# A change to a kernel

A Trainium2 kernel in raw Bass. Each change is traced through the code before it is run; then its result is given, and at the end why.

## The inputs

From the reference program:

~~~python
kernel_name = 'mk_adj_preln_d4_adj_r2_f394b6'
~~~

The reference program's inputs, by name, type and shape:

~~~text
x: float32 [32, 256, 128]
adj: int32 [32, 256, 256]
L0_gnn_W_msg: float32 [128, 128]
L0_gnn_W_upd: float32 [128, 128]
L0_gnn_bias: float32 [128]
L1_gnn_W: float32 [128, 128]
L1_gnn_b: float32 [128]
L1_gnn_a: float32 [64, 1]
L2_gnn_W1: float32 [64, 128]
L2_gnn_b1: float32 [64]
L2_gnn_g1: float32 [64]
L2_gnn_be1: float32 [64]
L2_gnn_W2: float32 [1, 64]
L2_gnn_b2: float32 [1]
L2_gnn_Wg: float32 [128, 128]
L2_gnn_bg: float32 [128]
L2_gnn_gg: float32 [128]
L2_gnn_beg: float32 [128]
L2_gnn_Wt: float32 [128, 256]
L2_gnn_bt: float32 [128]
~~~

## The kernel

This version passes the check below. Parts that the changes do not touch are left out, as marked.

~~~python
from contextlib import ExitStack
import concourse.bass as bass
from concourse import mybir
F32 = mybir.dt.float32
BF16 = mybir.dt.bfloat16
I32 = mybir.dt.int32
U32 = mybir.dt.uint32
ALU = mybir.AluOpType
ACT = mybir.ActivationFunctionType
AX_X = mybir.AxisListType.X
P = 128
B = 32
N = 256
F = 128
T = N // P
HEADS = 4
HD = F // HEADS
MID = 64
HALF = N // 2
GROUPS = 4
ROWS = P // GROUPS
STEPS = ROWS // 2
CHUNK = GROUPS * T * HALF
WRAP = N + HALF
RING = 4
PAIR_BANKS = 4
# ... lines 27 to 40 stand in the diff
def sweep(eng, depth, body):
    first = depth + 2 + depth % 2
    for n in range(first):
        body(n, n % 2)
    with eng.Fori(first // 2, B // 2) as pair:
        body(pair * 2, 0)
# ... lines 47 to 62 stand in the diff
        def sem(name):
            return ctx.enter_context(nc.semaphore(name))
        XR = sb("XR", [P, B * N])
        MN = sb("MN", [P, B * T * N], BF16)
        HT3 = sb("HT3", [P, B * WRAP])
        YG = sb("YG", [P, B * N])
        H = sb("H", [P, 2, T, F])
# ... lines 70 to 75 stand in the diff
        ZU = D[:, 1, 1, 0:2 * T * F].rearrange("p (s n) -> p s n", s=2)
        PR = D[:, 0:2, :, :]
        PTA = D[:, 2:4, :, :]
        V = L[:, 0, 0:2 * T * HEADS * (HD + 1)].rearrange("p (s t h d) -> p s t h d", s=2, t=T, h=HEADS)
        TMP = L[:, 1, 0:N]
        EI = L[:, 1, N:N + 2 * T * HEADS].rearrange("p (s t h) -> p s t h", s=2, t=T)
        WJ = YG[:, 0:HEADS * P].rearrange("p (h i) -> p h i", h=HEADS)
        WV = YG[:, 1024:1024 + F + HEADS]
        BV = YG[0:1, 1280:1280 + F + HEADS]
        WM = YG[:, 2048:2048 + 2 * F].rearrange("p (h d) -> p h d", d=HD)
        W01 = YG[:, 2304:2304 + 2 * F]
        B0 = YG[:, 2560:2560 + F]
        WL1 = WV[:, 0:F]
        BL1 = YG[:, 2816:2816 + F]
# ... lines 90 to 110 stand in the diff
        MV = sb("MV", [P, 4])
        small = sb("small", [P, 64])
# ... lines 113 to 124 stand in the diff
        VP = sb("VP", [P, 2 * ROWS])
        WGT = sb("WGT", [P, F])
        WTT = sb("WTT", [P, 2, F])
        BTR = sb("BTR", [1, F])
        PSUM = ctx.enter_context(nc.psum_tensor("PSUM", [P, 4096], F32))
        PW = [PSUM[:, i * 1024:(i + 1) * 1024] for i in range(PAIR_BANKS)]
        PS = [PSUM[:, i * 512:(i + 1) * 512] for i in (6, 7)]
        B1, G1, BE1, W2C, B2C = (PC[:, i:i + 1] for i in range(5))
        BG, GG, BEG = (PC[:, i:i + 1] for i in range(5, 8))
        SCALE1, SHIFT1, C0, SC0 = (PC[:, i:i + 1] for i in range(8, 12))
        SCALEY, SHIFTY = PC[:, 12:13], PC[:, 13:14]
        SLIN = PC[:, 14:15]
# ... lines 137 to 141 left out
        x_loaded = [sem(f"x_loaded{i}") for i in range(X_LOADS)]
        par_loaded = sem("par_loaded")
        adj_loaded = [sem(f"adj_loaded{i}") for i in range(2)]
        const_made = sem("const_made")
        prep_pe = sem("prep_pe")
        prep_v = sem("prep_v")
        vchain = sem("vchain")
        vstep = sem("vstep")
        astep = sem("astep")
        pstep = sem("pstep")
        ln_ready = sem("ln_ready")
        sd_ready = sem("sd_ready")
        sd_root = sem("sd_root")
        names = ["h", "t", "ht"]
        R = {}
        for lay in ("0", "1", "2", "3"):
            for nme in names:
                R[nme + lay] = sem(f"{nme}_ready{lay}")
        z0 = sem("z0_ready"); zm0 = sem("zm0_ready"); zu0 = sem("zu0_ready"); a01_ready = sem("a01_ready")
        agg0 = sem("agg0_ready"); deg0 = sem("deg0"); rdeg0 = sem("rdeg0"); o0 = sem("o0"); xr0 = sem("xr0"); st0 = sem("st0")
        ve1 = sem("ve1_ready"); v1 = sem("v1_ready"); ej1 = sem("ej1_ready"); ei1 = sem("ei1_ready"); zmask1 = sem("zmask1"); zl1 = sem("zl1"); mx1 = sem("mx1")
# ... lines 163 to 170 stand in the diff
        norm_b = sem("norm_b"); tr_b = sem("tr_b"); trc_b = sem("trc_b"); h_b = sem("h_b"); yt_b = sem("yt_b"); ytc_b = sem("ytc_b")
        yg_b = sem("yg_b"); ygs_b = sem("ygs_b"); by_b = sem("by_b")
        bn_y = sem("bn_y"); yl1 = sem("yl1"); yl2 = sem("yl2"); hx = sem("hx"); o2 = sem("o2"); xr2 = sem("xr2"); st2 = sem("st2")
# ... lines 174 to 180 stand in the diff
            (B0[:, :], bias0.rearrange("(a f) -> a f", a=1).broadcast_to([P, F])),
            (BL1[:, :], b_l1.rearrange("(a f) -> a f", a=1).broadcast_to([P, F])),
            (AB[:, :], a_l1.rearrange("d a -> a d").broadcast_to([P, 2 * HD])),
            (W1N[:, :], w1), (WGN[:, :], wg), (WTN[:, :], wt),
# ... lines 185 to 189 left out
        for half in range(2):
            rows = slice(half * MID, (half + 1) * MID)
# ... lines 192 to 196 left out
        def _(sp):
            per = B // X_LOADS
            for i in range(X_LOADS):
                src = x[i * per:(i + 1) * per].rearrange("b (t p) f -> p (b t) f", p=P)
                dst = XR[:, i * per * N:(i + 1) * per * N].rearrange("p (g f) -> p g f", f=F)
                sp.dma_start(dst, src).then_inc(x_loaded[i], 16)
                if i == 0:
                    for dst, src in params:
                        with nc.allow_non_contiguous_dma(reason="a few parameters"):
                            sp.dma_start(dst, src).then_inc(par_loaded, 16)
            def known(value):
                return value if isinstance(value, int) else sp.snap(value)
            def load_adj(b, s):
                start, used = known(b * (N * N)), known(b - 1)
                wait(sp, a01_ready, used)
                sp.dma_start(AJ[:, s, :].rearrange("p (t j) -> p t j", t=T),
                             bass.AP(adj.tensor, start, [[N, P], [P * N, T], [1, N]])).then_inc(adj_loaded[s], 16)
            for b in range(2):
                load_adj(b, b)
# ... lines 216 to 233 stand in the diff
                sp.dma_start(bass.AP(out.tensor, start, [[F, P], [P * F, T], [1, F]]),
                             OUT[:, s, :].rearrange("p (t f) -> p t f", t=T)).then_inc(stored[s], 16)
            with sp.Fori(0, B // 2) as pair:
                store(pair * 2, 0)
                store(pair * 2 + 1, 1)
            for s in range(2):
                sp.wait_ge(stored[s], 16 * (B // 2))
        @block.gpsimd
        def _(pool):
            pool.memset(ident[:, :], 0.0).then_inc(const_made, 1)
            pool.memset(fold[:, :], 0.0).then_inc(const_made, 1)
# ... lines 245 to 247 left out
            for n, off in enumerate((0, MID, -MID)):
                pool.affine_select(out=fold[:, :], in_=fold[:, :], compare_op=ALU.not_equal, fill=1.0,
                                   base=off, pattern=[[-1, P]], channel_multiplier=1).then_inc(const_made, 1)
                pool.wait_ge(const_made, 4 + n)
            pool.memset(ones[:, :], 1.0).then_inc(const_made, 1)
        @block.scalar
# ... lines 254 to 260 stand in the diff
                    ins = act.activation(H[:, s, t, :], xr(b, t), ACT.Relu,
                                         bias=NBIAS[:, bass.ds(b * T + t, 1)], scale=RSTD[:, bass.ds(b * T + t, 1)])
                ins.then_inc(ready, 1)
            root(1)
            act.wait_ge(ln_ready, 1)
            def layer0(n, u):
                if has(n):
                    normalised(n, u, (R["t0"], n - 1), R["h0"])
                if has(n - 1):
                    act.wait_ge(R["t0"], n)
                    wait(act, z0, n - 2)
                    act.activation(HT[:, 1 - u, :], PS[1 - u][:, 0:N], ACT.Copy).then_inc(R["ht0"], 1)
                b, s = n - 2, u
                if has(b):
# ... lines 275 to 279 left out
                    act.activation(ZU[:, s, :], PW[s][:, 512:512 + N], ACT.Copy).then_inc(zu0, 1)
# ... lines 281 to 283 left out
            def layer1(n, u):
                b, s = n - 4, u
                if has(b):
                    for t in range(T):
                        act.wait_ge(mx1, b * T + t + 1)
                        for h in range(HEADS):
                            cols = slice(h * N, (h + 1) * N)
                            ins = act.activation(PR[:, s, t, cols], PR[:, s, t, cols], ACT.Exp,
                                                 bias=mx[:, s, t * HEADS + h:t * HEADS + h + 1])
                        ins.then_inc(p1, 1)
                def transposed_out(t):
                    if has(b):
                        act.wait_ge(pt1, b * T + t + 1)
                        wait(act, o1, b - 1)
                        act.activation(PTA[:, s, t, :], PW[2][:, :], ACT.Copy).then_inc(ptc1, 1)
# ... lines 299 to 309 left out
                if has(n - 1):
# ... lines 311 to 313 left out
                    act.activation(HT[:, 1 - u, :], PW[1][:, 0:N], ACT.Copy).then_inc(R["ht1"], 1)
# ... lines 315 to 320 left out
            root(3)
            act.wait_ge(ln_ready, 3)
            def layer2(n, u):
                if has(n):
# ... lines 325 to 368 stand in the diff
                    act.wait_ge(yg_b, b)
                    act.activation(YG[:, bass.ds((b - 1) * N, N)], PS[1][:, N:2 * N], ACT.Identity, bias=BG).then_inc(ygs_b, 1)
                if not has(b):
                    return
                if k == S_OUT_AT:
                    act.wait_ge(score_b, (b + 1) * STEPS)
                    wait(act, skewed, b * 32 + 16 if not isinstance(b, int) or b > 0 else 0)
                    act.activation(SS[:, :], PW[2][:, 0:N], ACT.Identity, bias=C0).then_inc(s_out, 1)
                if k == 6:
                    wait(act, yt_b, b)
                    for t in range(T):
                        ins = act.activation(H[:, 0, t, :], xr(b, t), ACT.Relu,
                                             bias=NBIAS[:, bass.ds(b * T + t, 1)], scale=RSTD[:, bass.ds(b * T + t, 1)])
                    ins.then_inc(h_b, 1)
                if k == EXP_AT:
                    act.wait_ge(max_b, b + 1)
                    for t in range(T):
                        ins = act.activation(SM[:, 0, t * N:(t + 1) * N], SM[:, 0, t * N:(t + 1) * N], ACT.Exp,
                                             bias=mx[:, 0, t:t + 1], accum_out=rs[:, 0, t:t + 1])
# ... lines 388 to 396 left out
            act.wait_ge(sd_ready, 5)
            act.activation(SCALEY, SCALEY, ACT.Sqrt).then_inc(sd_root, 1)
            def project(n, u):
                if has(n):
                    wait(act, yl2, n - 1)
                    act.activation(SM3[:, u, 0:N], YG[:, bass.ds(n * N, N)], ACT.Identity, bias=SHIFTY,
                                   scale=SCALEY).then_inc(yl1, 1)
                if has(n - 1):
                    wait(act, o2, n - 2)
                    act.activation(HT[:, 1 - u, :], HT3[:, bass.ds((n - 1) * WRAP, N)], ACT.Copy).then_inc(hx, 1)
# ... lines 407 to 410 left out
            def layer3(n, u):
                b, s = n - 4, u
                if has(b):
                    act.wait_ge(ms3, b + 1)
                    for t in range(T):
                        cols = slice(t * N, (t + 1) * N)
                        ins = act.activation(SM3[:, s, cols], SM3[:, s, cols], ACT.Exp, bias=mx[:, s, 2 + t:3 + t],
                                             scale=SCORE_SCALE, accum_out=rs[:, s, t:t + 1])
# ... lines 419 to 422 left out
                if has(n - 1):
                    act.wait_ge(R["t3"], n)
                    wait(act, g3, n - 2)
                    act.activation(HT[:, 1 - u, :], PS[0][:, 0:N], ACT.Copy).then_inc(R["ht3"], 1)
                if has(b):
                    act.wait_ge(tr3, b + 1)
                    wait(act, av3, b - 1)
                    act.activation(PT3[:, s, :], PS[1][:, :], ACT.Copy).then_inc(pt3, 1)
            sweep(act, 4, layer3)
        @block.tensor
        def _(pe):
# ... lines 434 to 438 left out
            pe.transpose(PS[0][:, 3 * P:4 * P], WTN[:, F:2 * F], ident[:, :]).then_inc(prep_pe, 1)
# ... lines 440 to 473 left out
            def layer1(n, u):
# ... lines 475 to 510 left out
                if has(n - 2):
                    pe.wait_ge(R["ht1"], n - 1)
                    wait(pe, zmask1, (n - 2) * T)
                    for h in range(HEADS):
                        ins = pe.matmul(PW[0][:, h * N:(h + 1) * N], WJ[:, h, :], HT[:, u, :], start=True, stop=True)
                    ins.then_inc(ej1, 1)
            sweep(pe, 5, layer1)
            def layer2(n, u):
                if has(n):
# ... lines 520 to 558 stand in the diff
                    wait(pe, s_out, b)
                at = ROWS - 1 - 2 * k
                for g in range(GROUPS):
                    ins = pe.matmul(PW[2][g * ROWS:(g + 1) * ROWS, 0:N], W2P[:, at:at + ROWS],
                                    L[:, k % 2, g * N:(g + 1) * N], start=k == 0, stop=k == STEPS - 1)
                ins.then_inc(score_b, 1)
            def linear_matmuls(k):
                at = ROWS - 1 - 2 * k
# ... lines 567 to 591 stand in the diff
                    return
                if k == FULL_AT:
                    pe.wait_ge(u_in, (b + 1) * 16)
                    wait(pe, mask_b, b)
                    blocks = [(U[:, 0, 0:P], U[:, 0, 0:P], True), (U[:, 0, P:N], U[:, 1, P:N], False),
                              (U[:, 1, P:N], U[:, 0, P:N], False), (U[:, 1, 0:P], U[:, 1, 0:P], True)]
                    for i, (own, other, diagonal) in enumerate(blocks):
                        dst = PS[0][:, i * P:(i + 1) * P]
                        pe.matmul(dst, ident[:, :], own, start=True, stop=False)
                        ins = pe.matmul(dst, other, ident[:, :], start=False, stop=not diagonal)
                        if diagonal:
                            ins = pe.matmul(dst, ident[:, :], eye0[:, :], start=False, stop=True)
                    ins.then_inc(full_b, 1)
                if k == TR_AT:
                    pe.wait_ge(norm_b, b + 1)
                    wait(pe, ygs_b, b)
                    for jt in range(T):
                        for it in range(T):
                            ins = pe.transpose(PS[1][:, jt * N + it * P:jt * N + (it + 1) * P],
                                               SM[:, 0, it * N + jt * P:it * N + (jt + 1) * P], ident[:, :])
                    ins.then_inc(tr_b, 1)
                if k == YT_AT:
                    pe.wait_ge(trc_b, b + 1)
                    pe.wait_ge(h_b, b + 1)
                    for jt in range(T):
                        ins = pe.matmul(PS[1][:, 0:N], H[:, 0, jt, :], PT[:, 0, jt * N:(jt + 1) * N],
                                        start=jt == 0, stop=jt == T - 1)
                    ins.then_inc(yt_b, 1)
                if k == YG_AT:
                    pe.wait_ge(ytc_b, b + 1)
                    pe.matmul(PS[1][:, N:2 * N], WGT[:, :], YT[:, :], start=True, stop=True).then_inc(yg_b, 1)
            second_pass(0)
            second_pass(1)
            with pe.Fori(2, B) as b:
                second_pass(b)
            score_matmuls(B - 1, STEPS - 1)
            for k in range(STEPS):
                pe_tail(B - 1, k)
            def project(n, u):
                b, s = n - 2, u
                if has(b):
                    pe.wait_ge(yl2, b + 1)
                    pe.wait_ge(hx, b + 1)
                    wait(pe, xr2, b - 1)
                    for t in range(T):
                        dst = PS[s][:, t * F:(t + 1) * F]
                        cols = slice(t * P, (t + 1) * P)
                        pe.matmul(dst, HT[:, s, cols], WTT[:, 0, :], start=True, stop=False)
# ... lines 640 to 676 left out
        def _(dve):
            done = [0]
            def chain(ins):
                done[0] += 1
                ins.then_inc(own, 1)
                dve.wait_ge(own, done[0])
            own = vchain
            def ln_stats(b, ready_count_sem=None):
                for t in range(T):
                    ins = dve.bn_stats(ST[:, bass.ds((b * T + t) * 6, 6)], xr(b, t))
                return ins
            def ln_finish(n_root, n_ln):
# ... lines 689 to 700 stand in the diff
                with dve.Fori(i * (B // X_LOADS), (i + 1) * (B // X_LOADS)) as b:
                    ins = ln_stats(b)
                    ins.then_inc(st0, 1)
# ... lines 704 to 708 left out
            for side in range(2):
                for h in range(HEADS):
                    dve.tensor_tensor(WM[:, side * HEADS + h, :], WL1[:, h * HD:(h + 1) * HD], ab[:, side, :], ALU.mult)
            chain(dve.tensor_copy(small[:, 63:64], B2C))
# ... lines 713 to 726 left out
            dve.tensor_copy(WTT[:, :, :].rearrange("p a f -> p (a f)"), PS[0][:, 2 * P:4 * P]).then_inc(prep_v, 1)
            def layer0(n, u):
# ... lines 729 to 736 left out
                if has(b):
                    dve.wait_ge(deg0, b + 1)
                    dve.reciprocal(rs[:, s, 2:2 + T], rs[:, s, 0:T]).then_inc(rdeg0, 1)
# ... lines 740 to 753 left out
                if has(b):
                    dve.wait_ge(o0, b + 1)
                    dve.scalar_tensor_tensor(xr(b), ZU[:, s, :], 0.0, xr(b), ALU.max, ALU.add).then_inc(xr0, 1)
# ... lines 757 to 760 left out
            def layer1(n, u):
# ... lines 762 to 782 left out
                if has(b):
                    dve.wait_ge(o1, b + 1)
                    o = PS[s][:, 0:T * HEADS * (HD + 1)].rearrange("p (h d) -> p h d", d=HD + 1)
                    dve.reciprocal(rs[:, s, :], o[:, :, HD]).then_inc(r1, 1)
                    dve.wait_ge(r1, b + 1)
                    per_head = rs[:, s, :].rearrange("p (h a) -> p h a", a=1).broadcast_to([P, T * HEADS, HD])
                    dve.tensor_tensor(TMP.rearrange("p (h d) -> p h d", d=HD), o[:, :, 0:HD], per_head,
                                      ALU.mult).then_inc(n1, 1)
                    dve.wait_ge(n1, b + 1)
                    dve.tensor_tensor(xr(b), xr(b), TMP, ALU.add).then_inc(xr1, 1)
# ... lines 793 to 797 left out
            def layer2(n, u):
                if has(n):
                    dve.wait_ge(R["t2"], n + 1)
                    dve.tensor_copy(HT3[:, bass.ds(n * WRAP, N)], PS[u][:, 0:N])
# ... lines 802 to 848 stand in the diff
            chain(dve.tensor_tensor(sm[:, 11:12], sm[:, 9:10], sm[:, 10:11], ALU.subtract))
            dve.tensor_scalar(SCALE1, sm[:, 11:12], EPS, None, ALU.add).then_inc(sd_ready, 1)
            dve.wait_ge(sd_root, 4)
            chain(dve.reciprocal(sm[:, 12:13], SCALE1))
            chain(dve.tensor_tensor(SCALE1, sm[:, 12:13], G1, ALU.mult))
            chain(dve.tensor_scalar(SLIN, SCALE1, 0.01 / 0.99, None, ALU.mult))
            chain(dve.tensor_tensor(sm[:, 13:14], sm[:, 8:9], B1, ALU.add))
            chain(dve.tensor_tensor(sm[:, 13:14], B1, sm[:, 13:14], ALU.subtract))
            chain(dve.scalar_tensor_tensor(SHIFT1, sm[:, 13:14], SCALE1, BE1, ALU.mult, ALU.add))
            chain(dve.tensor_scalar(sm[:, 14:15], W2C, 0.01, None, ALU.mult))
            chain(dve.tensor_scalar(sm[:, 15:16], W2C, 0.99, None, ALU.mult))
            chain(dve.tensor_tensor(sm[:, 16:17], sm[:, 14:15], SCALE1, ALU.mult))
            chain(dve.tensor_tensor(sm[:, 17:18], sm[:, 14:15], SHIFT1, ALU.mult))
            dve.scalar_tensor_tensor(sm[:, 18:19], SHIFT1, 0.0, sm[:, 15:16], ALU.max, ALU.mult).then_inc(vstep, 1)
            dve.memset(W2P[:, :], 0.0)
            chain(dve.memset(VP[:, :], 0.0))
            dve.memset(U[:, :, :], 0.0).then_inc(zeroed, 1)
            for half in range(2):
                rows = slice(half * MID, (half + 1) * MID)
                chain(dve.tensor_copy(W2P[rows, ROWS - 1 + half:ROWS + half], sm[rows, 15:16]))
            dve.wait_ge(pstep, 2)
            chain(dve.tensor_copy(VP[:, ROWS - 1:ROWS], PS[0][:, 0:1]))
            chain(dve.tensor_tensor(C0, PS[0][:, 2:3], B2C, ALU.add))
            chain(dve.tensor_tensor(SC0, PS[0][:, 3:4], C0, ALU.add))
            dve.tensor_scalar(eye0[:, :], ident[:, :], SC0, None, ALU.mult).then_inc(consts_b, 1)
# ... lines 874 to 898 stand in the diff
                if not has(b):
                    return
                if k == MASK_AT:
                    dve.wait_ge(full_b, b + 1)
                    wait(dve, tr_b, b)
                    dve.tensor_tensor(SM[:, 0, :], PS[0][:, :], mn(b), ALU.add).then_inc(mask_b, 1)
                    dve.wait_ge(mask_b, b + 1)
                    dve.tensor_reduce(mx[:, 0, 0:T], SM[:, 0, :].rearrange("p (t j) -> p t j", t=T), AX_X, ALU.max,
                                      negate=True).then_inc(max_b, 1)
                if k == NORM_AT:
                    dve.wait_ge(exp_b, b + 1)
                    dve.reciprocal(rs[:, 0, 2:2 + T], rs[:, 0, 0:T]).then_inc(rec_b, 1)
                    dve.wait_ge(rec_b, b + 1)
                    for t in range(T):
                        cols = slice(t * N, (t + 1) * N)
                        ins = dve.tensor_scalar(SM[:, 0, cols], SM[:, 0, cols], rs[:, 0, 2 + t:3 + t], None, ALU.mult)
                    ins.then_inc(norm_b, 1)
                if k == TRC_AT:
# ... lines 917 to 931 stand in the diff
                    dve_tail(b, k)
            dve.wait_ge(by_b, B)
            chain(dve.bn_aggr(MV[:, 0:2], BY[:, :].rearrange("p (g k) -> p g k", k=6)))
            dve.tensor_scalar(SCALEY, MV[:, 1:2], EPS, None, ALU.add).then_inc(sd_ready, 1)
            dve.wait_ge(sd_root, 5)
            chain(dve.reciprocal(MV[:, 2:3], SCALEY))
            chain(dve.tensor_tensor(SCALEY, MV[:, 2:3], GG, ALU.mult))
            chain(dve.tensor_tensor(MV[:, 3:4], MV[:, 0:1], SCALEY, ALU.mult))
            dve.tensor_tensor(SHIFTY, BEG, MV[:, 3:4], ALU.subtract).then_inc(bn_y, 1)
            def project(n, u):
                b, s = n - 3, 1 - u
                if has(b):
                    dve.wait_ge(o2, b + 1)
                    dve.tensor_tensor(xr(b), xr(b), PS[s][:, 0:N], ALU.add).then_inc(xr2, 1)
                if has(n - 1):
                    dve.wait_ge(yl1, n)
                    wait(dve, o2, n - 2)
                    dve.scalar_tensor_tensor(PT3[:, 1 - u, 0:N], SM3[:, 1 - u, 0:N], 0.01, SM3[:, 1 - u, 0:N],
                                             ALU.mult, ALU.max).then_inc(yl2, 1)
# ... lines 951 to 956 left out
            def layer3(n, u):
                b, s = n - 3, 1 - u
                if has(b):
                    dve.wait_ge(g3, b + 1)
                    wait(dve, tr3, b - 1)
                    dve.tensor_tensor(SM3[:, s, :], PW[s][:, 0:T * N], mn(b), ALU.add).then_inc(m3, 1)
                if has(n - 1):
                    dve.wait_ge(R["h3"], n)
                    dve.tensor_copy(YG[:, bass.ds((n - 1) * N, N)],
                                    H[:, 1 - u, :, :].rearrange("p t f -> p (t f)")).then_inc(hc3, 1)
# ... lines 967 to 971 left out
                if has(b):
                    dve.wait_ge(av3, b + 1)
                    dve.reciprocal(rs[:, s, 2:2 + T], rs[:, s, 0:T]).then_inc(rc3, 1)
                b, s = n - 3, 1 - u
                if has(b):
                    dve.wait_ge(mx3, b + 1)
                    dve.tensor_scalar(mx[:, s, 2:2 + T], mx[:, s, 0:T], SCORE_SCALE, None, ALU.mult).then_inc(ms3, 1)
# ... lines 979 to 1007 left out
~~~

## The check

Each version is built for the chip and then run in the instruction-level simulator with its race detector on. The run must end, and the outputs must be finite and agree with the reference within bounds. A version can fail by a data race, a semaphore race, a deadlock, NaN or inf, wrong values, a read of memory that it has not written, or a refusal by the build. The simulator fills memory that was never written with NaN and refuses most reads of bytes that still belong to an earlier tile. The race detector takes semaphore waits and drains, with what follows from them, as order. Queue order serves between TensorE's matmuls and transposes, except in the row-tile case below; on another engine it does not order a compute instruction's write after an earlier compute instruction's read, whatever the distance. It also counts as data races, when nothing orders them, two engines on one PSUM bank and 32-partition quadrant, reads included; two matmuls from different row tiles of one tiling mode into one bank and quadrant; and two Pool instructions in which different Q7 cores both read or both write the same 16 partitions, the cores being counted from each operand's start partition. A wait on an engine's compute instruction covers its earlier compute instructions. Most reads of SBUF or PSUM bytes last written under another tensor's name are refused, padding included.

## Change 1, to the kernel above

~~~diff
--- before.py
+++ after.py
@@ -27,14 +27,17 @@
 NEG = -9.0e15
 EPS = 1e-5
 SCORE_SCALE = float(F) ** -0.5
-ON_DVE = 3
-LINEAR_LAG = 3
-BN_LAG = 4
-SQ_LAG = 2
+KEPT = STEPS // 2
+MADE = STEPS - KEPT
+KEPT_SLOTS = 2
+SQ_LAG = 3
+KEEP_LAG = 3
+LINEAR_LAG = 6
 PAIRS = float(B * N * N)
-S_OUT_AT, EXP_AT = 1, 9
-FULL_AT, TR_AT, YT_AT, YG_AT = 6, 11, 13, 15
-MASK_AT, NORM_AT, TRC_AT, YTC_AT, BY_AT = 9, 12, 14, 15, 4
+BOUNCE_AT = 2
+S_OUT_AT, EXP_AT = 2, 10
+FULL_AT, TR_AT, YT_AT, YG_AT = 7, 11, 13, 15
+MASK_AT, NORM_AT, TRC_AT, YTC_AT, BY_AT = 9, 12, 15, 1, 6
 def wait(eng, sem, count):
     if not isinstance(count, int) or count > 0:
         eng.wait_ge(sem, count)
@@ -47,16 +50,13 @@
         body(pair * 2 + 1, 1)
     for n in range(B, B + depth):
         body(n, n % 2)
-def by_dve(k):
-    return (k + 8 - ON_DVE) // 8
-def linear_by_dve(k):
+def is_kept(k):
     return k % 2 == 0
-def linear_before(k):
-    return (k + 1) // 2
 def has(b):
     return not isinstance(b, int) or 0 <= b < B
 def build(nc, x, adj, w_msg, w_upd, bias0, w_l1, b_l1, a_l1, w1, b1, g1, be1, w2, b2, wg, bg, gg, beg, wt, bt, out):
     skew = nc.dram_tensor("skew", (T, P, N), F32, kind="Internal")
+    kept = nc.dram_tensor("kept", (B * KEPT, P, CHUNK), F32, kind="Internal")
     with ExitStack() as ctx:
         def sb(name, shape, dt=F32):
             return ctx.enter_context(nc.sbuf_tensor(name, shape, dt))
@@ -70,6 +70,7 @@
         HT = sb("HT", [P, 2, N])
         D = sb("D", [P, RING, 2, CHUNK])
         L = sb("L", [P, 2, CHUNK])
+        K = sb("K", [P, KEPT_SLOTS, CHUNK])
         AJ = D[:, 0, 0, :].bitcast(I32).rearrange("p (s n) -> p s n", s=2)
         A01 = D[:, 0, 1, :].rearrange("p (s n) -> p s n", s=2)
         ZM = D[:, 1, 0, 0:2 * T * (F + 1)].rearrange("p (s t f) -> p s t f", s=2, t=T)
@@ -90,21 +91,21 @@
         AB = YG[:, 2944:2944 + 2 * HD]
         WGN = YG[:, 3008:3008 + F]
         WTN = YG[:, 3136:3136 + 2 * F]
-        BN = YG[:, 4096:4096 + B * 2 * 2 * 6]
-        SD = YG[:, 5120:5120 + B * (STEPS - 2)]
-        SQ = YG[:, 6144:6144 + B * (STEPS - 2)]
+        SD = YG[:, 5120:5120 + B * STEPS]
+        SQ = YG[:, 6144:6144 + B * STEPS]
         SM = sb("SM", [P, 1, T * N])
         PT = sb("PT", [P, 1, T * N])
         SM3 = D[:, 0, 0, :].rearrange("p (s n) -> p s n", s=2)
         OUT = D[:, 1, 0, 0:2 * N].rearrange("p (s n) -> p s n", s=2)
         PT3 = D[:, 0, 1, :].rearrange("p (s n) -> p s n", s=2)
-        SS = sb("SS", [P, N])
-        U = sb("U", [P, T, N])
-        YT = sb("YT", [P, N])
-        ST = sb("ST", [P, B * T * 6])
-        MS = sb("MS", [P, B * T])
-        VA = sb("VA", [P, B * T])
-        VB = sb("VB", [P, B * T])
+        SS = HT[:, 0, :]
+        YT = HT[:, 1, :]
+        STATS = sb("STATS", [P, B * T * 8])
+        ST = STATS[:, 0:B * T * 6]
+        MS = STATS[:, B * T * 6:B * T * 7]
+        VB = STATS[:, B * T * 7:B * T * 8]
+        U = STATS[:, :].rearrange("p (t j) -> p t j", t=T)
+        VA = HT[:, 0, 0:B * T]
         RSTD = sb("RSTD", [P, B * T])
         NBIAS = sb("NBIAS", [P, B * T])
         BY = sb("BY", [P, B * 6])
@@ -113,12 +114,12 @@
         mx = sb("mx", [P, 2, 8])
         rs = sb("rs", [P, 2, 8])
         ident = sb("ident", [P, P])
-        eye0 = sb("eye0", [P, P])
-        fold = sb("fold", [P, P])
+        eye0 = H[:, 1, 0, :]
+        fold = YG[:, 7168:7168 + P]
         ones = sb("ones", [P, P])
         WA = sb("WA", [P, 2 * HEADS])
         CE = sb("CE", [P, 2 * HEADS])
-        W1N = sb("W1N", [MID, F])
+        W1N = YG[0:MID, 7424:7424 + F]
         W1T = sb("W1T", [P, 2 * MID])
         PC = sb("PC", [P, 16])
         W2P = sb("W2P", [P, 2 * ROWS])
@@ -163,8 +164,9 @@
         p1 = sem("p1_ready"); pt1 = sem("pt1_ready"); ptc1 = sem("ptc1_ready"); o1 = sem("o1_ready")
         r1 = sem("r1"); n1 = sem("n1"); xr1 = sem("xr1"); st1 = sem("st1")
         ht3 = sem("ht3")
-        diff_a = sem("diff_a"); absact_a = sem("absact_a"); absdve_a = sem("absdve_a"); pair_a = sem("pair_a")
-        sq_a = sem("sq_a"); bn_a = sem("bn_a"); consts_b = sem("consts_b")
+        diff_a = sem("diff_a"); abs_a = sem("abs_a"); pair_a = sem("pair_a")
+        sq_a = sem("sq_a"); out_a = sem("out_a"); stored_a = [sem(f"stored_a{i}") for i in range(2)]; back_b = [sem(f"back_b{i}") for i in range(KEPT_SLOTS)]
+        consts_b = sem("consts_b")
         diff_b = sem("diff_b"); abs_b = sem("abs_b"); pair_b = sem("pair_b"); relu_b = sem("relu_b"); lin_b = sem("lin_b"); direct_b = sem("direct_b"); score_b = sem("score_b")
         s_out = sem("s_out"); skewed = sem("skewed"); zeroed = sem("zeroed"); u_in = sem("u_in")
         full_b = sem("full_b"); mask_b = sem("mask_b"); max_b = sem("max_b"); exp_b = sem("exp_b"); rec_b = sem("rec_b")
@@ -174,7 +176,6 @@
         g3 = sem("g3"); m3 = sem("m3"); mx3 = sem("mx3"); ms3 = sem("ms3"); e3 = sem("e3"); tr3 = sem("tr3"); pt3 = sem("pt3"); hc3 = sem("hc3"); av3 = sem("av3")
         rc3 = sem("rc3"); fin3 = sem("fin3"); stored = [sem(f"stored{i}") for i in range(2)]
         TILES = B * T
-        LINEARS = linear_before(STEPS)
         block = ctx.enter_context(nc.Block())
         params = [
             (W01[:, 0:F], w_msg), (W01[:, F:2 * F], w_upd), (WL1[:, :], w_l1),
@@ -216,18 +217,39 @@
             with sp.Fori(1, B // 2) as pair:
                 load_adj(pair * 2, 0)
                 load_adj(pair * 2 + 1, 1)
+            def keep(b):
+                for m in range(KEPT):
+                    start, ready = known(b * (KEPT * P * CHUNK)), known(b * KEPT + m + 1)
+                    sp.wait_ge(out_a, ready)
+                    sp.dma_start(bass.AP(kept, start + m * P * CHUNK, [[CHUNK, P], [1, CHUNK]]),
+                                 L[:, m % 2, :]).then_inc(stored_a[m % 2], 16)
+            with sp.Fori(0, B) as b:
+                keep(b)
+            for i in range(2):
+                sp.wait_ge(stored_a[i], 16 * B * KEPT // 2)
             sp.wait_ge(zeroed, 1)
             sp.dma_start(skew[:, :, :].rearrange("t p j -> p t j"), U[:, :, :]).then_inc(skewed, 16)
             sp.wait_ge(skewed, 16)
+            def back(b, m):
+                start, used = known(b * (KEPT * P * CHUNK)), known(b * KEPT + m - KEPT_SLOTS + 1)
+                wait(sp, lin_b, used)
+                sp.dma_start(K[:, m % KEPT_SLOTS, :],
+                             bass.AP(kept, start + m * P * CHUNK, [[CHUNK, P], [1, CHUNK]])).then_inc(back_b[m % KEPT_SLOTS], 16)
             def bounce(b):
                 sp.wait_ge(s_out, b + 1)
                 sp.dma_start(bass.AP(skew, 1, [[N + 1, P], [1, HALF]]), SS[:, 0:HALF]).then_inc(skewed, 16)
                 sp.dma_start(bass.AP(skew, P * N + 1, [[N + 1, P], [1, HALF - 1]]), SS[:, HALF + 1:N]).then_inc(skewed, 16)
                 sp.wait_ge(skewed, b * 32 + 48)
                 sp.dma_start(U[:, :, :], skew[:, :, :].rearrange("t p j -> p t j")).then_inc(u_in, 16)
-            bounce(0)
+            def second_pass(b):
+                for m in range(KEPT):
+                    back(b, m)
+                    if m == BOUNCE_AT and has(b - 1):
+                        bounce(b - 1)
+            second_pass(0)
             with sp.Fori(1, B) as b:
-                bounce(b)
+                second_pass(b)
+            bounce(B - 1)
             def store(b, s):
                 start, ready = known(b * (N * F)), known(b + 1)
                 sp.wait_ge(fin3, ready)
@@ -254,7 +276,7 @@
         def _(act):
             def root(n):
                 act.wait_ge(sd_ready, n)
-                act.activation(VA[:, :], VA[:, :], ACT.Sqrt).then_inc(sd_root, 1)
+                act.activation(VA, VA, ACT.Sqrt).then_inc(sd_root, 1)
             def normalised(b, s, free, ready):
                 wait(act, *free)
                 for t in range(T):
@@ -325,44 +347,53 @@
                     normalised(n, u, (R["t2"], n - 1), R["h2"])
             sweep(act, 0, layer2)
             def first_pass(b):
-                seen = 0
                 for k in range(STEPS):
                     n = b * STEPS + k
-                    if k % 8 != ON_DVE:
-                        act.wait_ge(diff_a, n + 1)
-                        act.activation(D[:, k % RING, :, :], D[:, k % RING, :, :], ACT.Abs,
-                                       accum_out=SD[:, bass.ds(b * (STEPS - 2) + seen, 1)]).then_inc(absact_a, 1)
-                        seen += 1
+                    act.wait_ge(diff_a, n + 1)
+                    act.activation(D[:, k % RING, :, :], D[:, k % RING, :, :], ACT.Abs,
+                                   accum_out=SD[:, bass.ds(n, 1)]).then_inc(abs_a, 1)
                     if k >= SQ_LAG:
                         squares(b, k - SQ_LAG)
-                for k in range(STEPS - SQ_LAG, STEPS):
-                    squares(b, k)
+                    elif has(b - 1):
+                        squares(b - 1, k - SQ_LAG + STEPS)
             def squares(b, k):
-                if k % 8 == ON_DVE:
-                    return
-                i = k - by_dve(k)
-                act.wait_ge(pair_a, b * STEPS + k + 1)
-                act.activation(PW[k % PAIR_BANKS][:, :], PW[k % PAIR_BANKS][:, :], ACT.Square,
-                               accum_out=SQ[:, bass.ds(b * (STEPS - 2) + i, 1)]).then_inc(sq_a, 1)
-            with act.Fori(0, B) as b:
+                n = b * STEPS + k
+                if is_kept(k):
+                    act.wait_ge(out_a, b * KEPT + k // 2 + 1)
+                else:
+                    act.wait_ge(pair_a, n + 1)
+                act.activation(PW[k % PAIR_BANKS], PW[k % PAIR_BANKS], ACT.Square,
+                               accum_out=SQ[:, bass.ds(n, 1)]).then_inc(sq_a, 1)
+            first_pass(0)
+            with act.Fori(1, B) as b:
                 first_pass(b)
+            for k in range(STEPS - SQ_LAG, STEPS):
+                squares(B - 1, k)
             act.wait_ge(sd_ready, 4)
             act.activation(SCALE1, SCALE1, ACT.Sqrt).then_inc(sd_root, 1)
             act.wait_ge(consts_b, 1)
             def relus(b, k):
                 n = b * STEPS + k
-                act.wait_ge(pair_b, n + 1)
                 wait(act, score_b, n - 1)
-                act.activation(L[:, k % 2, :], PW[k % 2][:, :], ACT.Relu, bias=SHIFT1, scale=SCALE1).then_inc(relu_b, 1)
+                if is_kept(k):
+                    m = k // 2
+                    act.wait_ge(back_b[m % KEPT_SLOTS], (b * (KEPT // KEPT_SLOTS) + m // KEPT_SLOTS + 1) * 16)
+                    source = K[:, m % KEPT_SLOTS, :]
+                else:
+                    act.wait_ge(pair_b, b * MADE + k // 2 + 1)
+                    source = PW[k // 2 % 2]
+                act.activation(L[:, k % 2, :], source, ACT.Relu, bias=SHIFT1, scale=SCALE1).then_inc(relu_b, 1)
             def second_pass(b):
                 for k in range(STEPS):
-                    n = b * STEPS + k
-                    act.wait_ge(diff_b, n + 1)
-                    act.activation(D[:, k % RING, :, :], D[:, k % RING, :, :], ACT.Abs).then_inc(abs_b, 1)
-                    if k > 0:
+                    if not is_kept(k):
+                        d = D[:, k // 2 % RING, :, :]
+                        act.wait_ge(diff_b, b * MADE + k // 2 + 1)
+                        act.activation(d, d, ACT.Abs).then_inc(abs_b, 1)
+                        if k > 1:
+                            relus(b, k - 2)
+                        elif has(b - 1):
+                            relus(b - 1, STEPS - 1)
                         relus(b, k - 1)
-                    elif has(b - 1):
-                        relus(b - 1, STEPS - 1)
                     act_tail(b - 1, k)
             def act_tail(b, k):
                 if k == 1 and has(b - 1):
@@ -520,39 +551,31 @@
                     wait(pe, ht3, n - 1)
                     transposes(n, u, PS[u], R["h2"], R["t2"])
             sweep(pe, 0, layer2)
-            def pair_matmuls(k, slots):
+            def pair_matmuls(d, channels):
                 for c in range(2):
                     for half in range(2):
-                        ins = pe.matmul(PW[k % slots][half * MID:(half + 1) * MID, c * 512:(c + 1) * 512], W1T[:, 0:MID],
-                                        D[:, k % RING, half, c * 512:(c + 1) * 512], start=True, stop=True)
+                        ins = pe.matmul(channels[half * MID:(half + 1) * MID, c * 512:(c + 1) * 512], W1T[:, 0:MID],
+                                        d[:, half, c * 512:(c + 1) * 512], start=True, stop=True)
                 return ins
             def first_pass(b):
                 for k in range(STEPS):
                     n = b * STEPS + k
-                    if k % 8 == ON_DVE:
-                        pe.wait_ge(absdve_a, b * 2 + by_dve(k))
-                    else:
-                        pe.wait_ge(absact_a, b * (STEPS - 2) + k + 1 - by_dve(k))
-                    j = k - PAIR_BANKS
-                    if j % 8 == ON_DVE:
-                        wait(pe, bn_a, b * 2 + by_dve(j))
-                    else:
-                        wait(pe, sq_a, b * (STEPS - 2) + j + 1 - by_dve(j))
-                    pair_matmuls(k, PAIR_BANKS).then_inc(pair_a, 1)
+                    pe.wait_ge(abs_a, n + 1)
+                    wait(pe, sq_a, n - PAIR_BANKS + 1)
+                    pair_matmuls(D[:, k % RING, :, :], PW[k % PAIR_BANKS]).then_inc(pair_a, 1)
             first_pass(0)
             with pe.Fori(1, B) as b:
                 first_pass(b)
             pe.wait_ge(vstep, 1)
-            pe.matmul(PS[0][:, 0:1], W1T[:, :], small[:, 0:1], start=True, stop=False)
-            pe.matmul(PS[0][:, 0:1], fold[:, :], small[:, 1:2], start=False, stop=True)
+            pe.matmul(PS[0][:, 0:1], W1T[:, :], small[:, 0:1], start=True, stop=True)
             pe.matmul(PS[0][:, 1:2], fold[:, :], small[:, 2:3], start=True, stop=True).then_inc(pstep, 1)
             pe.wait_ge(vstep, 2)
             pe.matmul(PS[0][:, 0:1], W1N[:, :], small[0:MID, 16:17], start=True, stop=True)
             pe.matmul(PS[0][:, 2:4], ones[0:MID, :], small[0:MID, 17:19], start=True, stop=True).then_inc(pstep, 1)
             pe.wait_ge(consts_b, 1)
             def score_matmuls(b, k):
-                if linear_by_dve(k):
-                    pe.wait_ge(lin_b, b * LINEARS + linear_before(k) + 1)
+                if is_kept(k):
+                    pe.wait_ge(lin_b, b * KEPT + k // 2 + 1)
                 else:
                     pe.wait_ge(relu_b, b * STEPS + k + 1)
                 if k == 0:
@@ -567,25 +590,28 @@
                 for half in range(2):
                     for g in range(GROUPS):
                         ins = pe.matmul(PW[2][g * ROWS:(g + 1) * ROWS, 0:N], VP[:, at - half:at - half + ROWS],
-                                        D[:, k % RING, half, g * N:(g + 1) * N], start=False, stop=False)
+                                        D[:, k // 2 % RING, half, g * N:(g + 1) * N], start=False, stop=False)
                 ins.then_inc(direct_b, 1)
             def second_pass(b):
                 for k in range(STEPS):
-                    n = b * STEPS + k
-                    pe.wait_ge(abs_b, n + 1)
-                    if linear_by_dve(k - 2):
-                        wait(pe, lin_b, b * LINEARS + linear_before(k - 2) + 1)
-                    else:
-                        wait(pe, relu_b, n - 1)
-                    pair_matmuls(k, 2).then_inc(pair_b, 1)
-                    if not linear_by_dve(k) and k > 1:
-                        linear_matmuls(k)
-                    if k > 0:
-                        score_matmuls(b, k - 1)
-                    elif has(b - 1):
-                        score_matmuls(b - 1, STEPS - 1)
-                    if k == 1:
-                        linear_matmuls(k)
+                    if not is_kept(k):
+                        n = b * MADE + k // 2
+                        pe.wait_ge(abs_b, n + 1)
+                        wait(pe, relu_b, b * STEPS + k - 3)
+                        pair_matmuls(D[:, k // 2 % RING, :, :], PW[k // 2 % 2]).then_inc(pair_b, 1)
+                        if k == 1:
+                            if has(b - 1):
+                                score_matmuls(b - 1, STEPS - 1)
+                        elif k == 3:
+                            score_matmuls(b, 0)
+                            linear_matmuls(1)
+                            linear_matmuls(3)
+                            score_matmuls(b, 1)
+                            score_matmuls(b, 2)
+                        else:
+                            linear_matmuls(k)
+                            score_matmuls(b, k - 2)
+                            score_matmuls(b, k - 1)
                     pe_tail(b - 1, k)
             def pe_tail(b, k):
                 if not has(b):
@@ -689,12 +715,12 @@
                 s = ST[:, :].rearrange("p (g k) -> p g k", k=6)
                 chain(dve.tensor_tensor(MS[:, :], s[:, :, 1], s[:, :, 4], ALU.add))
                 chain(dve.tensor_tensor(VB[:, :], s[:, :, 1], s[:, :, 4], ALU.subtract))
-                chain(dve.tensor_tensor(VA[:, :], s[:, :, 2], s[:, :, 5], ALU.add))
+                chain(dve.tensor_tensor(VA, s[:, :, 2], s[:, :, 5], ALU.add))
                 chain(dve.tensor_tensor(VB[:, :], VB[:, :], VB[:, :], ALU.mult))
-                chain(dve.tensor_scalar(VA[:, :], VA[:, :], 1.0 / F, EPS, ALU.mult, ALU.add))
-                dve.scalar_tensor_tensor(VA[:, :], VB[:, :], 0.25, VA[:, :], ALU.mult, ALU.add).then_inc(sd_ready, 1)
+                chain(dve.tensor_scalar(VA, VA, 1.0 / F, EPS, ALU.mult, ALU.add))
+                dve.scalar_tensor_tensor(VA, VB[:, :], 0.25, VA, ALU.mult, ALU.add).then_inc(sd_ready, 1)
                 dve.wait_ge(sd_root, n_root)
-                chain(dve.reciprocal(RSTD[:, :], VA[:, :]))
+                chain(dve.reciprocal(RSTD[:, :], VA))
                 dve.scalar_tensor_tensor(NBIAS[:, :], MS[:, :], -0.5, RSTD[:, :], ALU.mult, ALU.mult).then_inc(ln_ready, 1)
             for i in range(X_LOADS):
                 dve.wait_ge(x_loaded[i], 16)
@@ -802,47 +828,39 @@
                     dve.tensor_copy(HT3[:, bass.ds(n * WRAP + N, HALF)], PS[u][:, 0:HALF]).then_inc(ht3, 1)
             sweep(dve, 0, layer2)
             dve.wait_ge(ht3, B)
-            def differences(b, k, halves=(0, 1)):
+            def differences(b, k, slot, halves=(0, 1)):
                 for half in halves:
                     at = b * WRAP + 2 * k + half
                     ahead = bass.AP(HT3, at + 1, [[B * WRAP, P], [ROWS, GROUPS], [P - 1, T], [1, HALF]])
                     here = bass.AP(HT3, at, [[B * WRAP, P], [ROWS, GROUPS], [P, T], [0, HALF]])
-                    ins = dve.tensor_tensor(D[:, k % RING, half, :].rearrange("p (g t d) -> p g t d", g=GROUPS, t=T),
+                    ins = dve.tensor_tensor(D[:, slot, half, :].rearrange("p (g t d) -> p g t d", g=GROUPS, t=T),
                                             ahead, here, ALU.subtract)
                 return ins
+            def take_out(b, k):
+                if not is_kept(k):
+                    return
+                m = k // 2
+                dve.wait_ge(pair_a, b * STEPS + k + 1)
+                wait(dve, stored_a[m % 2], (b * (KEPT // 2) + m // 2) * 16)
+                dve.tensor_copy(L[:, m % 2, :], PW[k % PAIR_BANKS]).then_inc(out_a, 1)
             def first_pass(b):
                 for k in range(STEPS):
-                    n = b * STEPS + k
-                    wait(dve, pair_a, n - RING + 1)
-                    differences(b, k).then_inc(diff_a, 1)
-                    if k % 8 == ON_DVE:
-                        dve.wait_ge(diff_a, n + 1)
-                        bits = D[:, k % RING, :, :].bitcast(U32)
-                        dve.tensor_scalar(bits, bits, 0x7FFFFFFF, None, ALU.bitwise_and).then_inc(absdve_a, 1)
-                    if k % 8 == ON_DVE + BN_LAG:
-                        m = b * 2 + k // 8
-                        dve.wait_ge(pair_a, n - BN_LAG + 1)
-                        for c in range(2):
-                            ins = dve.bn_stats(BN[:, bass.ds(m * 12 + c * 6, 6)], PW[ON_DVE % PAIR_BANKS][:, c * 512:(c + 1) * 512])
-                        ins.then_inc(bn_a, 1)
+                    wait(dve, pair_a, b * STEPS + k - RING + 1)
+                    differences(b, k, k % RING).then_inc(diff_a, 1)
+                    if k >= KEEP_LAG:
+                        take_out(b, k - KEEP_LAG)
+                    elif has(b - 1):
+                        take_out(b - 1, k - KEEP_LAG + STEPS)
             first_pass(0)
             with dve.Fori(1, B) as b:
                 first_pass(b)
-            dve.wait_ge(absact_a, B * (STEPS - 2))
-            dve.wait_ge(sq_a, B * (STEPS - 2))
-            dve.wait_ge(bn_a, B * 2)
+            for k in range(STEPS - KEEP_LAG, STEPS):
+                take_out(B - 1, k)
+            dve.wait_ge(abs_a, B * STEPS)
+            dve.wait_ge(sq_a, B * STEPS)
             sm = small
-            bnv = BN.rearrange("p (g k) -> p g k", k=3)
             chain(dve.tensor_reduce(sm[:, 0:1], SD, AX_X, ALU.add))
-            chain(dve.tensor_reduce(sm[:, 3:4], SQ, AX_X, ALU.add))
-            chain(dve.tensor_reduce(sm[:, 4:5], bnv[:, :, 1], AX_X, ALU.add))
-            chain(dve.tensor_reduce(sm[:, 5:6], bnv[:, :, 2], AX_X, ALU.add))
-            chain(dve.tensor_tensor(bnv[:, :, 1], bnv[:, :, 1], bnv[:, :, 1], ALU.mult))
-            chain(dve.tensor_reduce(sm[:, 6:7], bnv[:, :, 1], AX_X, ALU.add))
-            half_bank = 256.0
-            chain(dve.tensor_scalar(sm[:, 1:2], sm[:, 4:5], half_bank, None, ALU.mult))
-            chain(dve.scalar_tensor_tensor(sm[:, 7:8], sm[:, 6:7], half_bank, sm[:, 5:6], ALU.mult, ALU.add))
-            dve.tensor_tensor(sm[:, 2:3], sm[:, 7:8], sm[:, 3:4], ALU.add).then_inc(vstep, 1)
+            dve.tensor_reduce(sm[:, 2:3], SQ, AX_X, ALU.add).then_inc(vstep, 1)
             dve.wait_ge(pstep, 1)
             chain(dve.tensor_scalar(sm[:, 8:10], PS[0][:, 0:2], 2.0 / PAIRS, None, ALU.mult))
             chain(dve.tensor_tensor(sm[:, 10:11], sm[:, 8:9], sm[:, 8:9], ALU.mult))
@@ -874,25 +892,25 @@
             dve.wait_ge(zeroed, 1)
             def second_pass(b):
                 for k in range(STEPS):
-                    n = b * STEPS + k
-                    if linear_by_dve(k - RING):
-                        wait(dve, pair_b, n - RING + 1)
-                    else:
-                        wait(dve, direct_b, b * (STEPS - LINEARS) + k - RING + 1 - linear_before(k - RING))
-                    differences(b, k, [0])
-                    if k >= LINEAR_LAG:
-                        linear(b, k - LINEAR_LAG)
-                    elif has(b - 1):
-                        linear(b - 1, k - LINEAR_LAG + STEPS)
-                    differences(b, k, [1]).then_inc(diff_b, 1)
+                    if not is_kept(k):
+                        m = k // 2
+                        wait(dve, direct_b, b * MADE + m - RING + 1)
+                        differences(b, k, m % RING, [0])
+                        if k > LINEAR_LAG:
+                            linear(b, k - 1 - LINEAR_LAG)
+                        elif has(b - 1):
+                            linear(b - 1, k - 1 - LINEAR_LAG + STEPS)
+                        differences(b, k, m % RING, [1]).then_inc(diff_b, 1)
                     dve_tail(b - 1, k)
             def linear(b, k):
-                if not linear_by_dve(k):
-                    return
                 dve.wait_ge(relu_b, b * STEPS + k + 1)
-                dve.scalar_tensor_tensor(L[:, k % 2, :], PW[k % 2][:, :], SLIN, L[:, k % 2, :], ALU.mult,
+                dve.scalar_tensor_tensor(L[:, k % 2, :], K[:, k // 2 % KEPT_SLOTS, :], SLIN, L[:, k % 2, :], ALU.mult,
                                          ALU.add).then_inc(lin_b, 1)
             def dve_tail(b, k):
+                if k == YTC_AT and has(b - 1):
+                    dve.wait_ge(yt_b, b)
+                    wait(dve, yg_b, b - 1)
+                    dve.tensor_copy(YT[:, :], PS[1][:, 0:N]).then_inc(ytc_b, 1)
                 if k == BY_AT and has(b - 1):
                     dve.wait_ge(ygs_b, b)
                     dve.bn_stats(BY[:, bass.ds((b - 1) * 6, 6)], YG[:, bass.ds((b - 1) * N, N)]).then_inc(by_b, 1)
@@ -917,15 +935,11 @@
                     dve.wait_ge(tr_b, b + 1)
                     wait(dve, yt_b, b)
                     dve.tensor_copy(PT[:, 0, :], PS[1][:, :]).then_inc(trc_b, 1)
-                if k == YTC_AT:
-                    dve.wait_ge(yt_b, b + 1)
-                    wait(dve, yg_b, b)
-                    dve.tensor_copy(YT[:, :], PS[1][:, 0:N]).then_inc(ytc_b, 1)
             second_pass(0)
             second_pass(1)
             with dve.Fori(2, B) as b:
                 second_pass(b)
-            for k in range(STEPS - LINEAR_LAG, STEPS):
+            for k in range(STEPS - LINEAR_LAG, STEPS, 2):
                 linear(B - 1, k)
             for b in (B - 1, B):
                 for k in range(STEPS):
~~~

### Trace

1. The hunks in order:
   - Constants: `KEPT = 8`, `MADE = 8`, `LINEAR_LAG = 6`, new `*_AT` slots.
   - DRAM `kept`, SBUF `K`. `SS`, `YT` and `VA` become views of HT, and ST, MS, VB and U views of STATS. `eye0` goes into H, and `fold` and `W1N` into YG.
   - Semaphores: `abs_a`, `out_a`, `stored_a`, `back_b` replace `absact_a`, `absdve_a`, `bn_a`.
   - SP: `keep`, `back`, and `bounce` inside `second_pass`.
   - ACT: `Abs` for all k, `squares`, `relus` from K or PW.
   - PE: in `second_pass`, pair matmuls only for odd k, regrouped scores.
   - DVE: `take_out`, no bn path, `linear` with K as source, YTC moved to the next sweep.

2. Does SBUF still fit? In bytes:
   - XR, MN, YG and D take 131072, and HT3 49152, for 180224.
   - H and HT (4096) give 184320, L and K (16384) 200704, SM, PT and STATS (6144) 206848.
   - RSTD, NBIAS and BY (1280) give 208128.
   - MV, small, mx and rs (400) give 208528, ident and ones (1024) 209552, WA and CE (64) 209616.
   - W1T, PC, W2P and VP (1088) give 210704, and WGT, WTT and BTR (2048) 212752.

   The Trainium skill's SBUF page gives about 208 KiB usable, which is 212992. It fits, by less than 100 bytes, on the printed allocations.

3. Do the new aliases collide?
   - STATS has 64 * 8 = 512 columns, which is T * N. U is zeroed after layer 2's DVE waits on `R["t2"]`, which follow `h2` and `ln_ready`, so MS and VB have been read.
   - `fold` (7168 to 7296) and `W1N` (7424 to 7552) miss SD (5120 to 5632), SQ (6144 to 6656) and the parameters (below 3392). YG reaches column 7168 only in the second pass, after `pstep`.
   - `eye0` in H slot 1 is written after the last `t2`; the second pass writes only `H[:, 0, ...]`.

   These close.

4. Is the first pass ordered?
   - `take_out(k-3)` waits `pair_a`, copies PW and increments `out_a`. `squares` waits `out_a` for even k, so ACT's in-place write follows the DVE read.
   - PE waits `sq_a` at n-3, which covers pair n-4 in the same PW.
   - L slot m % 2 waits `stored_a` at (4b + m//2) * 16. For b=1, m=2 that is 80, five stores, exactly those previously made from slot 0.
   - The last trip leaves k = 13, 14, 15 to the epilogue, and `take_out` acts on 14 only. SP's final waits are 16 * 32 * 8 / 2 = 2048 each.

   Could it cycle? PE pair n needs square n-4, done by ACT at step n-1. That needs `take_out(n-4)`, which DVE does at step n-1 once pair n-4 exists. No cycle.

5. Are the statistics whole? SD now sums both halves for every k, so the column `small[:, 1:2]` and its fold matmul are not needed. SQ covers all 512 pairs and is folded through `small[:, 2:3]`. `2.0 / PAIRS` keeps its meaning. The values close.

6. Are the second-pass buffers guarded?
   - K: `back(b, m)` waits `lin_b` at 8b + m - 1, which is the use of m-2. `relus` waits (4b + m//2 + 1) * 16, so each K slot has one load in flight.
   - PW: PE waits `relu_b` at 16b + k - 3, which is relu k-4, the earlier user of that slot.
   - D: DVE waits `direct_b` at 8b + m - 3, which is direct m-4.
   - L: `relus` waits `score_b` at n-1, which covers score n-2.

   No open access appears here.

7. At which DVE step does `linear(b, k')` run? The lines are `if k > LINEAR_LAG: linear(b, k - 1 - LINEAR_LAG)`. With 6: k=7 does 0, k=9 does 2, k=11 does 4, k=13 does 6, k=15 does 8. The next sweep's k=1, 3, 5 do 10, 12, 14. The epilogue `range(10, 16, 2)` agrees, so none is missed.

8. When does PE need them? `score_matmuls(b, k)` for even k waits `lin_b` at 8b + k//2 + 1.
   - PE k=3 issues score 0, then linear_matmuls 1 and 3, then scores 1 and 2. They need linear 0 and 2, from DVE k=7 and k=9.
   - PE k=5 issues scores 3 and 4. Score 4 waits `lin_b >= 8b + 3`, from DVE k=11.
   - PE k=7 issues scores 5 and 6. Score 6 waits `lin_b >= 8b + 4`, from DVE k=13.

   Then comes `pe_tail(b - 1, 7)` with `FULL_AT = 7`.

9. Does b=0 run through by itself? Its tails have b = -1 and do nothing. DVE m=4 (k=9) needs `direct_b >= 1`, supplied by PE k=3 after score 0, and score 0 needs DVE k=7. DVE m=5 needs direct 2, also from PE k=3. Linear 10, 12 and 14 run at sweep 1's k=1, 3, 5. There DVE needs `direct_b` at 5, 6 and 7. PE k=9 (direct 5), k=11 (6) and k=13 (7) each issue their direct matmuls before the blocked score. The b=0 sweep proceeds.

10. Does DVE reach the steps of sweep b=1 that PE needs? `dve_tail(0, 9)` runs at k=9 after its differences, with `if k == MASK_AT: dve.wait_ge(full_b, b + 1)`, so it waits `full_b >= 1`. By then linear 0 and 2 of b=1 have run, and `lin_b` can reach 8 + 2 = 10. The only increment of `full_b` is in PE's `if k == FULL_AT` block, after PE's k=5 and k=7 bodies. At k=5, `score_matmuls(1, 4)` waits `lin_b >= 11`. The eleventh increment is DVE's `linear(1, 4)` at k=11, behind the k=9 tail in DVE's own stream.

11. Can another path break the cycle? `lin_b` is incremented only in `linear`, and `full_b` only in `pe_tail`. Waits on each engine are taken in program order, so PE cannot issue the full_b matmuls past the blocked score. SP's bounce for b=0 follows `back(1, 2)`, which needs `lin_b >= 9`, met at DVE k=7. So `u_in` can arrive, yet that does not release PE at score 4. In the old code PE step k needed DVE step k+2, so PE's full at 6 was reachable before DVE's mask at 9. Now PE step k needs DVE step k+6, while FULL to MASK is only two steps. The cycle is closed.

12. Forecast: the closest space and alias questions close, and the first pass completes. In sweep b=1, PE waits for `lin_b` 11 while DVE waits for `full_b` 1, each owed by the other's later instruction, on every schedule. No race or bad value was found ahead of it. The run is expected to hang.

Verdict before the run: it deadlocks (chance of passing: 3 in 100).

### Result

The version deadlocked.

~~~text
DeadlockException: Deadlock detected!
simulate(): machine quiescent with 33 timeline(s) still parked — deadlock:
  core 0 I-1355: parked on SemWait { wait: SyncWait { sync_type: semaphore, id: 171, ant_name: Some("score_b"), wait_mode: sem_ge_imm, wait_value: Some(21), wait_reg: None }, receive_overhead_ns: 4 }
  core 0 I-3147: parked on SemWait { wait: SyncWait { sync_type: semaphore, id: 169, ant_name: Some("lin_b"), wait_mode: sem_ge_imm, wait_value: Some(11), wait_reg: None }, receive_overhead_ns: 29 }
  core 0 I-5356: parked on SemWait { wait: SyncWait { sync_type: semaphore, id: 176, ant_name: Some("full_b"), wait_mode: sem_ge_imm, wait_value: Some(1), wait_reg: None }, receive_overhead_ns: 7 }
[cut]
~~~

## Trying a fix

Step 10 found it: `lin_b` 11 is PE's score 4 and `full_b` 1 is DVE's mask; `score_b` 21 is ACT's `relus(1, 6)`, parked behind them. TR/TRC and YT/YTC, four steps apart, would cycle too. `LINEAR_LAG = 2` clears all three without moving tails.

~~~diff
--- before.py
+++ after.py
@@ -33,5 +33,5 @@
 SQ_LAG = 3
 KEEP_LAG = 3
-LINEAR_LAG = 6
+LINEAR_LAG = 2
 PAIRS = float(B * N * N)
 BOUNCE_AT = 2
~~~

PE step k now needs linear k-1 from DVE step k+2, so steps 7, 11 and 13 reach their tails before DVE's waits at 9, 15 and next 1. Linear k-3 needs only relu k-3 from ACT step k-2, whose score comes from PE step k-4, or at k=5 from PE step 3. The sweep and epilogue still make every even linear once. Buffer guards keep their counts. The left-out ACT epilogue and a fault hidden after sweep 1 remain the risk. Chance of passing: 84 in 100.

The patched version passed the check.

The pass confirms that `LINEAR_LAG = 2` cures the deadlock; the patched version was not run on a chip. It adds no wait. It gives up the change's longer gap between a relu and its linear. The TR/TRC and YT/YTC cycles rest on the code alone, as no run reached them. Linear k-3 does not need "only" its relu: `wait(dve, direct_b, ...)` stands before it in the same DVE step.

## Why change 1 failed

The deciding rule is that of a cycle: two waits never end when the increment that each needs stands behind the other wait in the other engine's instruction stream. Here PE's `lin_b` 11 stands behind DVE's wait for `full_b` 1, and `full_b` 1 stands behind PE's wait for `lin_b` 11. Before the change, `linear(b, k - LINEAR_LAG)` with 3 ran linear k-3 at DVE step k, and the mask came three steps after FULL. A chip would hang too; the Trainium skill on debugging hangs names unsatisfiable semaphore waits as a cause.

The trace in hindsight. The forecast was right; steps 8, 10 and 11 decided it. Step 11's "PE step k needed DVE step k+2" in the old code holds for odd k only: at step 6 the furthest need is linear 4, from DVE step 7, so its conclusion that FULL was reachable stands. Step 3 closes without testing the HT aliases `SS`, `YT` and `VA`, an omission; the pass found no fault there. The trace also stopped at the first cycle and did not compare TR with TRC or YT with YTC, where the lag of 6 closes cycles as well. The patched version keeps all the tail slots of the change and passes with the lag alone shortened.

To carry over. When a software pipeline's lag or the step of one of its stages changes, recompute for each engine the step at which every semaphore wait is met, and compare it with every pair of tail stages that wait the other way, through the sweep where those tails first become active and across the sweep boundary.
